# A change to a kernel

A Trainium2 kernel in raw Bass. Each change is traced through the code before it is run; then its result is given, and at the end why.

## The inputs

From the reference program:

~~~python
kernel_name = 'mk_metaformer_d1_conv_nchw256_r2_3d605d'
~~~

The reference program's inputs, by name, type and shape:

~~~text
x: float32 [16, 128, 32, 32]
L0_conv_m1_Win: float32 [2048, 1024]
L0_conv_m1_convw: float32 [1024, 1, 4]
L0_conv_m1_convb: float32 [1024]
L0_conv_m1_Wx: float32 [68, 1024]
L0_conv_m1_Wdt: float32 [1024, 64]
L0_conv_m1_bdt: float32 [1024]
L0_conv_m1_Alog: float32 [1024, 2]
L0_conv_m1_D: float32 [1024]
L0_conv_m1_Wout: float32 [1024, 1024]
L0_conv_m2_Win: float32 [2048, 1024]
L0_conv_m2_convw: float32 [1024, 1, 4]
L0_conv_m2_convb: float32 [1024]
L0_conv_m2_Wx: float32 [68, 1024]
L0_conv_m2_Wdt: float32 [1024, 64]
L0_conv_m2_bdt: float32 [1024]
L0_conv_m2_Alog: float32 [1024, 2]
L0_conv_m2_D: float32 [1024]
L0_conv_m2_Wout: float32 [1024, 1024]
L0_conv_ln1_g: float32 [1024]
L0_conv_ln1_b: float32 [1024]
L0_conv_ln2_g: float32 [1024]
L0_conv_ln2_b: float32 [1024]
L0_conv_W_mid: float32 [128, 128]
L0_conv_W_spa: float32 [1024, 1024]
L0_conv_b_spa: float32 [1024]
L0_conv_W_res: float32 [128, 128]
L0_ffn_W_gat: float32 [128, 16]
L0_ffn_att_src: float32 [4, 4]
L0_ffn_att_dst: float32 [4, 4]
L0_ffn_b_gat: float32 [16]
L0_ffn_ln_gamma: float32 [16]
L0_ffn_ln_beta: float32 [16]
L0_ffn_W1: float32 [4, 128, 256]
L0_ffn_b1: float32 [4, 256]
L0_ffn_W2: float32 [4, 256, 128]
L0_ffn_b2: float32 [4, 128]
L0_ffn_edge_index: int32 [2, 524288]
~~~

## The kernel

This version passes the check below. Parts that the changes do not touch are left out, as marked.

~~~python
from contextlib import ExitStack
import concourse.bass as bass
from concourse import mybir
ALU = mybir.AluOpType
ACT = mybir.ActivationFunctionType
AX = mybir.AxisListType
F32 = mybir.dt.float32
BF16 = mybir.dt.bfloat16
I32 = mybir.dt.int32
P = 128
LOG_P = 7
B, C, S = 16, 128, 1024
# ... lines 13 to 16 left out
QW = 512
# ... lines 18 to 23 left out
HEADS, EXP = 4, 4
H16 = HEADS * EXP
# ... lines 26 to 38 left out
FR = 64
LOG_FR = 6
# ... lines 41 to 44 left out
WIDE = 2 * FR
WINDOW = P + FR
ROW = H16 + 2 * HEADS
TR = 256
SUMS = HEADS * (EXP + 1)
OUTS = SUMS + HEADS
class Chain:
    def __init__(self, eng, sem, base=0):
        self.eng, self.sem, self.base, self.n = eng, sem, base, 0
# ... lines 54 to 117 left out
def sort_places(plan):
    stages, groups = {}, {}
    tick, turn, last = 0, 0, None
# ... lines 121 to 125 left out
    for n, (kind, _, _) in enumerate(plan):
# ... lines 127 to 144 left out
def program(nc, a, stop=99):
# ... lines 146 to 148 left out
    def sem(name):
        return ctx.enter_context(nc.semaphore(name))
# ... lines 151 to 153 left out
    with ctx:
# ... lines 155 to 162 left out
        def wait_apart(eng, *waits):
            for sem_, n in waits:
                eng.wait_ge(sem_, n)
            eng.sem_inc(s_passed, 1)
# ... lines 167 to 186 left out
        one_f = big[:, 8 * FR:8 * FR + WIDE]
        at = 8 * FR + WIDE
# ... lines 189 to 192 left out
        def merge(v, ck, y, width, work, hop_k):
            merge_k = [work[:, n * WIDE:(n + 1) * WIDE] for n in range(2)]
            kept = work[:, 2 * WIDE:4 * WIDE].rearrange("p (x f) -> p x f", x=2)
            half_k = work[:, 4 * WIDE:5 * WIDE + 1].bitcast(I32)
            drop = work[:, 5 * WIDE + 1:6 * WIDE + 2]
            n_drop = merge_k[0]
            edge_f = work[:, 6 * WIDE + 2:6 * WIDE + 2 + FR]
            node_i = work[:, 3 * WIDE:3 * WIDE + FR].bitcast(I32)
            loop_k = work[:, 3 * WIDE + FR:4 * WIDE].bitcast(I32)
            node_x = work[:, 0:FR + 1].bitcast(I32)
            edge_i = work[:, WIDE:WIDE + FR].bitcast(I32)
            v.tensor_copy(lo_at[:, y], next_lo)
            v.memset(half_k[:, WIDE:WIDE + 1], 0)
# ... lines 206 to 210 left out
            for to, op in ((merge_k[0][:, 0:FR], ALU.min), (merge_k[0][:, FR:WIDE], ALU.max)):
# ... lines 212 to 214 left out
            for n, b in enumerate(range(LOG_FR - 1, -1, -1)):
# ... lines 216 to 222 left out
            ck(v.tensor_scalar(half_k[:, 0:WIDE], merged, KEY_LAST, None, ALU.logical_shift_right))
            v.tensor_scalar(odd, half_k[:, 0:WIDE], 1, None, ALU.bitwise_and)
            ck(v.scalar_tensor_tensor(out=next_one, in0=half_k[:, 0:WIDE], scalar=1.0, in1=half_k[:, 1:WIDE + 1],
                                      op0=ALU.add, op1=ALU.is_equal))
            ck(v.tensor_tensor(drop[:, 1:WIDE + 1], next_one, odd, ALU.is_gt))
            yield
            ck(v.tensor_tensor_scan(n_drop[:], one_f, drop[:, 0:WIDE], 0.0, ALU.mult, ALU.add))
# ... lines 230 to 232 left out
            for b in range(LOG_FR):
                d = 1 << b
                ck(v.tensor_scalar(hop_k, kept_i[:, 1], b, 1, ALU.logical_shift_right, ALU.bitwise_and), wait_apart)
                ck(v.copy_predicated(kept[:, :, 0:WIDE - d], hop_k[:, d:WIDE].unsqueeze(1)
                                     .to_broadcast([P, 2, WIDE - d]), kept[:, :, d:WIDE]))
# ... lines 238 to 255 left out
            v.sem_inc(s_idx, 1)
# ... lines 257 to 263 left out
        turns = [n for n, step in enumerate(plan) if step[0] == TURN]
# ... lines 265 to 272 left out
        with ExitStack() as st, nc.Block() as block:
# ... lines 274 to 413 left out
            firsts_at = {(e, (1, 2, 4, 2)[n % 4]): n for n, e in enumerate(ends)}
            roots_at = {(e + (n % 4 == 2), (1, 2, 0, 2)[n % 4]): n for n, e in enumerate(ends)}
            seconds_at = {(e + (n % 4 > 0), (3, 0, 2, 0)[n % 4]): n for n, e in enumerate(ends)}
            mids_at = {(e + 1 + (n % 4 == 2), (3, 6, 3, 6)[n % 4]): n for n, e in enumerate(ends[:B])}
            outs_at = {e + 1 + (n % 4 == 2): n for n, e in enumerate(ends)}
            rests_at = {e - (n % 4 != 2): n for n, e in enumerate(ends) if n >= B}
# ... lines 420 to 423 left out
            first_hop = big[:, big_at:big_at + WIDE].bitcast(I32)
# ... lines 425 to 436 left out
            w_att = zst_f[:, 832:832 + 2 * H16].rearrange("p (n h e) -> p n h e", n=2, h=HEADS)
            att = zst_f[:, 896:896 + 2 * H16].rearrange("p (n x) -> p n x", n=2)
# ... lines 439 to 441 left out
            def _(sp):
# ... lines 443 to 477 left out
                def store_rows(b):
                    if 0 <= b < B:
                        sp.wait_ge(s_row, b + 1)
                        with nc.allow_non_contiguous_dma(reason="a row of the table to a node"):
# ... lines 482 to 530 left out
                for t in range(STEPS):
# ... lines 532 to 584 left out
                    if t == SEARCH - 1:
                        sp.wait_ge(s_cmp, done_at[-1])
                        with nc.allow_non_contiguous_dma(reason="one key of a row"):
# ... lines 588 to 598 left out
                    if t == SEARCH + 5:
                        sp.wait_ge(s_len, 1)
                        with nc.allow_non_contiguous_dma(reason="three places of a row"):
# ... lines 602 to 608 left out
                    if t == TOK_AT - 2:
# ... lines 610 to 613 left out
                        sp.dma_start(w_row[:, 0:H16], a["W_gat"]).then_inc(s_tw, 16)
                        for n, name in enumerate(("att_src", "att_dst")):
# ... lines 616 to 685 left out
            def _(t_):
# ... lines 687 to 729 left out
                def spread(s, b):
                    t_.wait_ge(s_dte, dt_use(KC * s, b))
                    t_.matmul(dt_ps[:], ident[0:XD, DTR + b:DTR + b + 1].to_broadcast([XD, P]), dbl[:],
# ... lines 733 to 785 left out
                for b in range(B):
                    t_.wait_ge(s_xs, b + 1)
                    t_.wait_ge(s_pa, b)
                    for h in range(HALF):
# ... lines 790 to 792 left out
                        last = t_.matmul(out_ps[:, 2 + h], ident[0:1, 0:1].to_broadcast([1, P]), b_spa[:, h * QW:(h + 1) * QW],
# ... lines 794 to 849 left out
            def _(s_):
# ... lines 851 to 894 left out
                def softplus(j):
# ... lines 896 to 903 left out
                    s_.activation(soft[x], soft[x], ACT.Exp, scale=-1.0).then_inc(s_ach, 1)
                def decay(j):
                    x, m, jj = j % 2, layer(j // KC), j % KC
                    s_.wait_ge(s_dt, j + 1)
                    for i, d in enumerate((dec0, dec1)):
                        last = s_.activation(d[x], soft[x], ACT.Exp, scale=rate[:, m, jj, i:i + 1])
# ... lines 910 to 967 left out
                s_.activation(rate[:], rate[:], ACT.Exp).then_inc(s_rate, 1)
# ... lines 969 to 1037 left out
            def _(v):
# ... lines 1039 to 1232 left out
                for t in range(STEPS):
# ... lines 1234 to 1236 left out
                    norms((t, 0))
                    early(t)
                    conv(t)
                    norms((t, 1))
                    early(t)
                    tick((t, 0))
                    table_rows(t - TOK_AT - 2)
                    tokens_first(t - TOK_AT)
                    scan(t - SCAN_AT - 1, t - TOK_AT)
                    early(t)
                    norms((t, 2))
                    early(t)
                    tick((t, 1))
                    norms((t, 3))
                    early(t)
                    step_size(t - SCAN_AT)
                    tick((t, 2))
                    for q in range(TICKS, max(EARLY_TICKS)):
                        tick((t, q))
                    norms((t, 4))
                    early(t)
                    if t == SEARCH:
                        v.wait_ge(s_first, 32)
                        for y in range(3):
                            op = v.tensor_scalar(before[:, y], firsts, bounds[:, y:y + 1], None, ALU.is_lt)
                        ck(op)
                        ck(v.tensor_reduce(n_rows[:], before, AX.X, ALU.add))
                        ck(v.tensor_scalar(row_f[:], n_rows[:], -1.0, 0.0, ALU.add, ALU.max))
                        v.tensor_copy(row_i[:], row_f[:]).then_inc(s_rowi, 1)
                    if t == SEARCH + 2:
                        v.wait_ge(s_rows, 32)
                        rows_before(0)
                        v.sem_inc(s_rowi, 1)
                        rows_before(1)
                    if t == SEARCH + 3:
                        v.wait_ge(s_rows, 48)
                        rows_before(2)
                        ck(v.scalar_tensor_tensor(out=ends_f[:], in0=row_f[:], scalar=float(KF), in1=n_in[:],
                                                  op0=ALU.mult, op1=ALU.add))
                        v.sem_inc(s_len, 1)
                        v.tensor_copy(row_pos[:], ends_f[:, 0:1])
                        ck(v.tensor_copy(b_pos[:], ends_f[:, 1:2]))
                        v.tensor_copy(key_at[:], row_pos[:]).then_inc(s_at, 1)
                        v.tensor_copy(b_at[:], b_pos[:])
                    if t == SEARCH + 6:
                        v.wait_ge(s_lend, 48)
                        ends = len_row.rearrange("x o p -> x (o p)")
                        ck(v.tensor_tensor(len_f, ends[:, 2 * P:3 * P], ends[:, P:2 * P], ALU.subtract))
                        ck(v.tensor_reduce(b_over[:], len_f, AX.X, ALU.max))
                        ck(v.tensor_scalar(b_over[:], b_over[:], float(FR - 1 - FIRST_LAST), float(FR), ALU.add, ALU.max))
                        ck(v.tensor_copy(lists_i[:], b_over[:]))
                        ck(v.tensor_scalar(lists_i[:], lists_i[:], LOG_FR, None, ALU.logical_shift_right))
                        v.sem_inc(s_rnd, 1)
                        v.wait_ge(s_tw, 48)
                        for n in range(2):
                            op = v.tensor_tensor(w_att[:, n].rearrange("p h e -> p (h e)"), w_row[:, 0:H16], att[:, n, :],
                                                 ALU.mult)
                        ck(op)
                        v.tensor_reduce(w_row[:, H16:ROW].rearrange("p (n h) -> p n h", n=2), w_att, AX.X,
                                        ALU.add).then_inc(s_wt, 1)
        ys = sb("ys", [P, SLOTS, EXP, QW], F32)
        y_d = scr["y"]
        n_last = sb("n_last", [P, BINS], F32)
        dst_n = sb("dst_n", [P, BINS, HEADS], F32)
        row_last = sb("row_last", [P, ROW], F32)
        s_gc = sem("s_gc")
        s_last = sem("s_last")
        s_more = sem("s_more")
        s_list = sem("s_list")
        s_got = [sem("s_got0"), sem("s_got1")]
        s_mch = sem("s_mch")
# ... lines 1308 to 1313 stand in the diff
        s_free = sem("s_free")
        s_turned = sem("s_turned")
        s_copied = sem("s_copied")
        s_under = sem("s_under")
        s_mw = sem("s_mw")
        s_hid = sem("s_hid")
        s_gelu = sem("s_gelu")
        s_yp = sem("s_yp")
        s_yc = sem("s_yc")
        s_yst = [sem(f"s_yst{n}") for n in range(SLOTS)]
        s_rem = sem("s_rem")
        s_remd = sem("s_remd")
        s_count = sem("s_count")
        s_mine = sem("s_mine")
        s_pre = sem("s_pre")
        s_appended = sem("s_appended")
        s_sums = sem("s_sums")
        at = 3 * EXP * QW
        found = tokens[:, at:at + BINS * OUTS].rearrange("p (n x) -> p n x", x=OUTS)
        at += BINS * OUTS
        rows_n = tokens[:, at:at + BINS * ROW].rearrange("p (n x) -> p n x", x=ROW)
        spare_ring = tokens[:, at:at + EXP * QW]
        at += BINS * ROW
        more = tokens[:, at:at + BINS * SUMS].rearrange("p (n h e) -> p n h e", h=HEADS, e=EXP + 1)
        at += BINS * SUMS
        two = tokens[:, at:at + 2 * BINS * HEADS].rearrange("p (x n h) -> p x n h", x=2, h=HEADS)
        at += 2 * BINS * HEADS
        base = tokens[:, at:at + BINS * HEADS].rearrange("p (n h) -> p n h", h=HEADS)
        with ExitStack() as st, nc.Block() as block:
            F1 = FR + 1
            work = sb("work", [P, BINS // 8 * FR], F32, st)
            same = work[:].rearrange("p (n f) -> p n f", f=FR)
            first_n = sb("first_n", [P, HEADS, WINDOW], F32, st)
            rem = sb("rem", [P, 1], F32, st)
            rem_row = sb("rem_row", [1, P], F32, st)
            slots_f = sb("slots_f", [1, 1], F32, st)
            slots_i = sb("slots_i", [1, 1], I32, st)
            of_last = sb("of_last", [P, HEADS, EXP], F32, st)
            sum_at = sb("sum_at", [P, 1], F32, st)
            sum_cap = sb("sum_cap", [P, 1], F32, st)
            out_at = sb("out_at", [P, 2, 1], I32, st)
            b_first = sb("b_first", [P, FIRST_LAST + 1], I32, st)
            b_k = sb("b_k", [P, FR], I32, st)
            place_f = sb("place_f", [P, BINS], F32, st)
            list_at = sb("list_at", [P, 1], F32, st)
            n_nodes = sb("n_nodes", [P, 1], F32, st)
            b_node = sb("b_node", [P, BINS], I32, st)
            follows = sb("follows", [P, FR], F32, st)
            got = big[:, big_at:big_at + 2 * FR * ROW].rearrange("p (y f x) -> p y f x", f=FR, x=ROW)
            big_at += 2 * FR * ROW
            by_value = big[:, big_at:big_at + (H16 + HEADS) * FR].rearrange("p (x f) -> p x f", f=FR)
            big_at += (H16 + HEADS) * FR
            hold0 = sb("hold0", [P, HEADS, F1], F32, st)
            hold1 = sb("hold1", [P, HEADS, F1], F32, st)
            a_dst = sb("a_dst", [P, HEADS, F1], F32, st)
            sink = sb("sink", [P, HEADS, F1], F32, st)
            logit = sb("logit", [P, HEADS, F1], F32, st)
            peak = sb("peak", [P, HEADS, F1], F32, st)
            fall = sb("fall", [P, HEADS, FR], F32, st)
            under = sb("under", [P, HEADS, FR], F32, st)
            n_same = under[:].rearrange("p h f -> p (h f)")[:, 0:BINS]
            keep_ps = ps("keep_ps", [P, 3 * QW], F32, st)
            keep = keep_ps[:, 0:SUMS * F1].rearrange("p (h e f) -> p h e f", h=HEADS, e=EXP + 1)
            add = sb("add", [P, HEADS, EXP + 1, F1], F32, st)
            run = sb("run", [P, OUTS, F1], F32, st)
            dist_f = sb("dist_f", [P, FR], F32, st)
            dist = sb("dist", [P, FR], I32, st)
            hop_ps = ps("hop_ps", [P, QW], I32, st)
            hop = hop_ps[:, 0:LOG_FR * FR].rearrange("p (b f) -> p b f", f=FR)
            b_mark = hop_ps[:, LOG_FR * FR:QW]
            hop_n = keep_ps[:, SUMS * F1 + WIDE:SUMS * F1 + WIDE + LOG_2FR].bitcast(I32)
            of_last_n = got.rearrange("p y f x -> p (y f x)")[:, 0:BINS * H16]\
                .rearrange("p (n h e) -> p n h e", h=HEADS, e=EXP)
            sums = big[:, big_at:big_at + 2 * FR * OUTS].rearrange("p (y f x) -> p y f x", f=FR, x=OUTS)
            big_at += 2 * FR * OUTS
            w1 = big[:, big_at:big_at + EXP * D2].rearrange("p (e f) -> p e f", e=EXP)
            big_at += EXP * D2
            w2 = big[:, big_at:big_at + EXP * FH * P].rearrange("p (e f d) -> p e f d", e=EXP, f=FH)
            big_at += EXP * FH * P
            b1 = sb("b1", [P, EXP, FH], F32, st)
            b2 = sb("b2", [1, EXP, P], F32, st)
            hid = big[:, big_at:big_at + 2 * FH * QW].rearrange("p (x f n) -> p x f n", x=2, f=FH)
            big_at += 2 * FH * QW
            hid_ps = ps("hid_ps", [P, FH, QW], F32, st)
            y_ps = ps("y_ps", [P, 2, QW], F32, st)
            add_r = add[:].rearrange("p h e f -> p (h e) f")
# ... lines 1400 to 1406 stand in the diff
            def rounds(eng):
                return eng.value_load(rounds_i[0:1, 0:1], min_val=1, max_val=(NE + P + 2 * FD) // (2 * FD))
            def lists(eng):
                return eng.value_load(lists_i[0:1, 0:1], min_val=1, max_val=NE // FR)
            @block.sync
            def _(sp):
                sp.dma_start(w1, a["W1"].rearrange("e d f -> d e f")).then_inc(s_mw, 16)
                sp.dma_start(w2, a["W2"].rearrange("e (f p) d -> p e f d", p=P)).then_inc(s_mw, 16)
                with nc.allow_non_contiguous_dma(reason="small parameters, one to a partition"):
                    sp.dma_start(b1[:], a["b1"].rearrange("e (f p) -> p e f", p=P)).then_inc(s_mw, 16)
                sp.dma_start(b2[:], a["b2"].rearrange("(o e) d -> o e d", o=1)).then_inc(s_mw, 16)
                with nc.allow_non_contiguous_dma(reason="four columns of the table"):
                    sp.dma_start(dst_n[:], tab_d[:, H16 + HEADS:ROW].rearrange("(p n) h -> p n h", p=P)).then_inc(s_mw, 16)
                sp.dma_start(row_last[:], tab_d[M - 1:M, :].partition_broadcast(P)
                             .rearrange("p o n -> p (o n)")).then_inc(s_mw, 16)
                for g in range(NQ_ALL - SLOTS):
                    sp.wait_ge(s_yc, EXP * (g + 1))
                    sp.dma_start(y_d[g], ys[:, g % SLOTS].rearrange("p e n -> p (e n)")).then_inc(s_yst[g % SLOTS], 16)
                sp.wait_ge(s_rem, 1)
                with nc.allow_non_contiguous_dma(reason="a number of each partition"):
                    sp.dma_start(len_d[0:1, :].rearrange("o p -> p o"), rem[:]).then_inc(s_remd, 16)
                sp.wait_ge(s_remd, 16)
                sp.dma_start(rem_row[:], len_d[0:1, :]).then_inc(s_remd, 16)
                for n in range(SLOTS):
                    sp.wait_ge(s_yst[n], 16 * len(range(n, NQ_ALL - SLOTS, SLOTS)))
                sp.wait_ge(s_mw, 96)
                sp.wait_ge(s_yp, NQ_ALL * EXP)
                sp.dma_start(rows_n, tab_d[:, :].rearrange("(p n) x -> p n x", p=P)).then_inc(s_mine, 16)
                sp.wait_ge(s_appended, 1)
                sp.dma_start(found, sums_d[:, :].rearrange("(p r) x -> p r x", p=P)[:, 1:P + 1, :]).then_inc(s_sums, 16)
                for used in first_sems:
                    sp.sem_clear(used)
            @block.tensor
            def _(t):
                def hidden(n):
                    if n < NQ_ALL * EXP:
                        g, e = divmod(n, EXP)
                        if n:
                            t.wait_ge(s_gelu, n)
                        for f in range(FH):
                            last = t.matmul(hid_ps[:, f], w1[:, e, f * P:(f + 1) * P],
                                            tokens[:, g * QW:(g + 1) * QW], start=True, stop=True)
                        last.then_inc(s_hid, 1)
                t.wait_ge(s_mw, 96)
                hidden(0)
                for n in range(NQ_ALL * EXP):
                    e = n % EXP
                    hidden(n + 1)
                    if n >= 2:
                        t.wait_ge(s_yc, n - 1)
                    t.matmul(y_ps[:, n % 2], ident[0:1, 0:1].to_broadcast([1, P]),
                             b2[:, e, :].unsqueeze(1).to_broadcast([1, QW // P, P]), start=True, stop=False)
                    t.wait_ge(s_gelu, n + 1)
                    for c in range(QW // P):
                        for f in range(FH):
                            last = t.matmul(y_ps[:, n % 2, c * P:(c + 1) * P], hid[:, n % 2, f, c * P:(c + 1) * P],
                                            w2[:, e, f, :], start=False,
                                            stop=(c == QW // P - 1 and f == FH - 1))
                    last.then_inc(s_yp, 1)
            @block.gpsimd
            def _(g):
                g.iota(sum_cap[:], pattern=[[0, 1]], base=TR - FR, channel_multiplier=TR,
                       allow_small_or_imprecise_dtypes=True).then_inc(s_gc, 1)
                def load_keys():
                    g.indirect_dma_start(edge_k, None, sorted_d[:, :],
                                         bass.IndirectOffsetOnAxis(ap=key_at[:, 0:1], axis=0)).then_inc(s_key, 16)
                def load_first_last():
                    g.indirect_dma_start(b_first[:, 0:FIRST_LAST], None, sorted_d[:, :],
                                         bass.IndirectOffsetOnAxis(ap=b_at[:, 0:1], axis=0)).then_inc(s_last, 16)
                def load_last():
# ... lines 1477 to 1496 left out
                g.memset(run[:].rearrange("p x f -> p (x f)")[:, FIRST_LAST:OUTS * F1], 0.0)
# ... lines 1498 to 1502 left out
                g.sem_inc(s_free, 1)
                def more_lists():
                    with g.Fori(0, lists(g)):
                        g.wait_ge(s_more, 1)
                        g.sem_clear(s_more)
                        load_last()
                def pair(first, begin=False):
                    for y in range(2):
                        g.wait_ge(s_idx, 1)
                        g.sem_clear(s_idx)
# ... lines 1513 to 1517 left out
                        g.sem_clear(s_block)
# ... lines 1519 to 1528 left out
                g.sem_inc(s_appended, 1)
            @block.vector
            def _(v):
                def merged(ck, r, y, width):
                    v.wait_ge(s_key, 16 * r + 16)
                    for _ in merge(v, ck, y, width, work, hop_k):
                        pass
                def count(ck, keys):
                    part = BINS // 8
                    key = keys.bitcast(F32).unsqueeze(1).to_broadcast([P, part, FR])
                    for n in range(0, BINS, part):
                        mark = b_mark[:, n:n + part].bitcast(F32).unsqueeze(2).to_broadcast([P, part, FR])
# ... lines 1541 to 1543 left out
                def count_first(ck):
# ... lines 1545 to 1572 left out
                    v.tensor_scalar(bit, here, -1.0, 1.0, ALU.mult, ALU.add)
                    ck(v.tensor_scalar(word[0], list_w[:, 0:BINS], NO_NODE - (1 << LOG_LIST), None, ALU.bitwise_and))
                    ck(v.tensor_tensor(word[0], word[0], far, ALU.bitwise_or))
                    ck(v.copy_predicated(word[0], bit, gone), wait_apart)
                    for n, b in enumerate(range(LOG_P - 1, -1, -1)):
                        d = 1 << b
                        old, new = word[n % 2], word[(n + 1) % 2]
                        v.tensor_copy(new, old)
                        ck(v.tensor_scalar(bit, old, b, 1, ALU.logical_shift_right, ALU.bitwise_and))
                        ck(v.copy_predicated(new, bit, gone), wait_apart)
                        ck(v.copy_predicated(new[:, d:BINS], bit[:, 0:BINS - d], old[:, 0:BINS - d]), wait_apart)
                    last = word[LOG_P % 2]
                    v.tensor_scalar(far, last, NODE_AT, None, ALU.logical_shift_right)
                    ck(v.tensor_scalar(bit, last, LOG_LIST, (1 << LOG_LIST) - 1, ALU.logical_shift_right, ALU.bitwise_and))
                    ck(v.tensor_tensor(here, far, place_f[:], ALU.is_equal))
                    ck(v.tensor_tensor(node_f, here, bit, ALU.mult))
                    ck(v.tensor_tensor_scan(far_f, node_f, node_f, 0.0, ALU.max, ALU.max))
                    v.tensor_copy(n_last[:, 0:1], far_f[:, 0:1])
                    ck(v.tensor_tensor(n_last[:, 1:BINS], far_f[:, 1:BINS], far_f[:, 0:BINS - 1], ALU.subtract))
                def count_more():
                    with v.Fori(0, lists(v)) as i:
                        ck = Chain(v, s_list)
                        ck(v.tensor_scalar(b_pos[:], b_pos[:], float(FR), float(NE), ALU.add, ALU.min))
                        ck(v.tensor_copy(b_at[:], b_pos[:]))
                        v.sem_inc(s_more, 1)
                        v.wait_ge(s_last, 16 * i + 32)
                        count(ck, b_k[:])
                        v.sem_clear(s_list)
                def spread(x, n):
                    return x.unsqueeze(1).to_broadcast([P, n, FR])
                def compute(ck, y, n):
                    row = by_value
                    start = starts[:, y]
                    v.tensor_scalar(hold0[:, :, 1:F1], spread(start, HEADS), -1.0, 1.0, ALU.mult, ALU.add)
                    ck(v.tensor_scalar(follows[:], start, -1.0, 1.0, ALU.mult, ALU.add))
                    v.tensor_scalar(sink[:, :, 1:F1], spread(start, HEADS), -BIG, None, ALU.mult)
                    ck(v.tensor_tensor_scan(dist_f[:], one_f[:, 0:FR], follows[:], 0.0, ALU.mult, ALU.add))
                    ck(v.tensor_tensor(dist[:], dist_f[:], start, ALU.mult))
                    for b in range(LOG_FR):
                        d = 1 << b
                        ck(v.tensor_scalar(hop[:, b], dist[:], b, 1, ALU.logical_shift_right, ALU.bitwise_and), wait_apart)
                        if b + 1 < LOG_FR:
                            ck(v.copy_predicated(dist[:, 0:FR - d], hop[:, b, d:FR], dist[:, d:FR]))
                    old = first_n[:, :, 0:FR]
                    for b in range(LOG_FR - 1, -1, -1):
                        d = 1 << b
                        new = (under, fall)[b % 2][:]
                        ck(v.tensor_copy(new, old), wait_apart)
                        ck(v.copy_predicated(new[:, :, d:FR], hop[:, b, d:FR].unsqueeze(1).to_broadcast([P, HEADS, FR - d]),
                                             old[:, :, 0:FR - d]))
                        old = new
                    for b in range(LOG_2FR):
                        last = v.tensor_scalar(hop_n[:, b:b + 1], n_start_i[:, y], b, 1, ALU.logical_shift_right,
                                               ALU.bitwise_and)
                    ck(v.tensor_tensor(hold1[:, :, 1:F1], old, spread(start, HEADS), ALU.mult))
                    ck(v.tensor_tensor(hold1[:, :, 1:F1], hold1[:, :, 1:F1], spread(dummy[:, y], HEADS), ALU.add))
                    ck(v.tensor_tensor_scan(flat(a_dst), flat(hold0), flat(hold1), 0.0, ALU.mult, ALU.add), wait_apart)
                    for b in range(LOG_2FR):
                        d = 1 << b
                        ck(v.copy_predicated(first_n[:, :, 0:WINDOW - d], hop_n[:, b:b + 1].unsqueeze(2)
                                             .to_broadcast([P, HEADS, WINDOW - d]), first_n[:, :, d:WINDOW]), wait_apart)
                    v.wait_ge(s_turned, 1)
                    v.sem_clear(s_turned)
                    ck(v.tensor_tensor(logit[:, :, 1:F1], row[:, H16:H16 + HEADS], a_dst[:, :, 1:F1], ALU.add))
                    ck(v.scalar_tensor_tensor(out=logit[:, :, 1:F1], in0=logit[:, :, 1:F1], scalar=0.2,
                                              in1=logit[:, :, 1:F1], op0=ALU.mult, op1=ALU.max))
                    ck(v.tensor_tensor_scan(flat(peak), flat(sink), flat(logit), 0.0, ALU.add, ALU.max))
                    v.tensor_tensor(under[:], logit[:, :, 1:F1], peak[:, :, 1:F1], ALU.subtract).then_inc(s_under, 1)
                    ck(v.tensor_tensor(fall[:], peak[:, :, 0:FR], peak[:, :, 1:F1], ALU.subtract))
                    v.scalar_tensor_tensor(out=fall[:], in0=fall[:], scalar=0.0, in1=sink[:, :, 1:F1], op0=ALU.min,
# ... lines 1643 to 1650 stand in the diff
                    v.sem_clear(s_free)
                    v.tensor_copy(run[:, SUMS:OUTS, 0:FR], peak[:, :, 0:FR])
                    ck(v.tensor_tensor_scan(run[:, 0:SUMS].rearrange("p x f -> p (x f)"), keep_r.rearrange("p x f -> p (x f)"),
                                            add_r.rearrange("p x f -> p (x f)"), 0.0, ALU.mult, ALU.add),
                       wait_apart)
                    for b in range(LOG_FR):
                        d = 1 << b
                        ck(v.copy_predicated(run[:, :, 0:FR - d], hop[:, b, d:FR].unsqueeze(1)
                                             .to_broadcast([P, OUTS, FR - d]), run[:, :, d:FR]), wait_apart)
                    ck(v.tensor_scalar(out_at[:, y], lo_at[:, y], bin_f[:, 0:1], sum_cap[:, 0:1], ALU.add, ALU.min))
                    v.sem_inc(s_packed, 1)
                    v.tensor_copy(logit[:, :, 0:1], peak[:, :, n:n + 1])
                    v.tensor_copy(add_r[:, :, 0:1], run[:, 0:SUMS, n:n + 1])
                    ck(v.tensor_copy(hold1[:, :, 0:1], a_dst[:, :, n:n + 1]))
                v.memset(keep_ps[:], 0.0)
                v.wait_ge(s_gc, 1)
                ck = Chain(v, s_mch)
                v.tensor_copy(out_at[:, 1], sum_cap[:])
                v.wait_ge(s_mw, 96)
                v.memset(first_n[:, :, P:WINDOW], 0.0)
                ck(v.tensor_copy(first_n[:, :, 0:P].rearrange("p h n -> p n h"), dst_n[:]))
                v.wait_ge(s_gc, 2)
                ck(v.tensor_scalar(b_mark, b_node[:], KEY_LAST, LAST_KEY, ALU.logical_shift_left, ALU.bitwise_or))
                ck(v.tensor_scalar(b_pos[:], b_pos[:], float(FIRST_LAST - FR), None, ALU.add))
                v.sem_clear(s_mch)
                def loop_rounds(ck):
                    v.wait_ge(s_remd, 32)
                    ck(v.tensor_reduce(slots_f[:], rem_row[:], AX.X, ALU.max))
                    ck(v.tensor_scalar(slots_f[:], slots_f[:], float(2 * FD), float(2 * FD), ALU.add, ALU.max))
                    ck(v.tensor_copy(slots_i[:], slots_f[:]))
                    ck(v.tensor_scalar(slots_i[:], slots_i[:], LOG_GROUP, None, ALU.logical_shift_right))
                    ck(v.tensor_scalar(slots_i[:], slots_i[:], THIRD, None, ALU.mult))
                    ck(v.tensor_scalar(rounds_i[:], slots_i[:], 16, None, ALU.logical_shift_right))
                    v.sem_inc(s_count, 1)
                def own_and_last(ck):
                    v.wait_ge(s_mine, 16)
                    v.tensor_copy(of_last[:], row_last[:, 0:H16].rearrange("p (h e) -> p h e", e=EXP))
                    nodes, four = [P, BINS, HEADS], [P, BINS, HEADS, EXP]
                    a_src, to_dst = rows_n[:, :, H16:H16 + HEADS], rows_n[:, :, H16 + HEADS:ROW]
                    v.tensor_scalar(base, n_last[:].unsqueeze(2).to_broadcast(nodes), 0.0, -BIG, ALU.is_equal, ALU.mult)
                    v.tensor_tensor(two[:, 0], to_dst, a_src, ALU.add)
                    ck(v.tensor_tensor(two[:, 1], to_dst, row_last[:, H16:H16 + HEADS].unsqueeze(1).to_broadcast(nodes),
                                       ALU.add))
                    ck(v.scalar_tensor_tensor(out=two, in0=two, scalar=0.2, in1=two, op0=ALU.mult, op1=ALU.max))
                    ck(v.tensor_tensor(two[:, 1], two[:, 1], base, ALU.add))
                    ck(v.tensor_tensor(base, two[:, 0], two[:, 1], ALU.max))
                    ck(v.tensor_tensor(two, two, base.unsqueeze(1).to_broadcast([P, 2, BINS, HEADS]), ALU.subtract))
                    v.sem_inc(s_pre, 1)
                    v.wait_ge(s_pre, 2)
                    v.tensor_tensor(more[:, :, :, 0:EXP], rows_n[:, :, 0:H16].rearrange("p n (h e) -> p n h e", e=EXP),
                                    two[:, 0].unsqueeze(3).to_broadcast(four), ALU.mult)
                    ck(v.tensor_tensor(two[:, 1], two[:, 1], n_last[:].unsqueeze(2).to_broadcast(nodes), ALU.mult))
                    v.tensor_tensor(more[:, :, :, EXP:EXP + 1].rearrange("p n h o -> p n (h o)"), two[:, 0], two[:, 1], ALU.add)
                    ck(v.tensor_tensor(of_last_n, of_last[:].unsqueeze(1).to_broadcast(four),
                                       two[:, 1].unsqueeze(3).to_broadcast(four), ALU.mult))
                    ck(v.tensor_tensor(more[:, :, :, 0:EXP], more[:, :, :, 0:EXP], of_last_n, ALU.add))
                def pair(r, first):
                    ck = Chain(v, s_mch)
                    for y in range(2):
                        if first:
                            turn = r + y + 1 == 2 * PAIRS
                            merged(ck, r + y + 1, 1 - y, FD if turn else FR)
                            if r + y + 2 == 2 * PAIRS:
                                ck(v.scalar_tensor_tensor(out=rem[:], in0=next_lo, scalar=-1.0, in1=lo_cap,
                                                          op0=ALU.mult, op1=ALU.add))
                                ck(v.tensor_tensor(rem[:], rem[:], end_at[:], ALU.add))
                                ck(v.tensor_tensor(rem[:], rem[:], row_pos[:], ALU.subtract))
                                v.sem_inc(s_rem, 1)
                            if r + y == 0:
                                v.wait_ge(s_last, 16)
                                count_first(ck)
                                count_more()
                            if turn:
                                loop_rounds(ck)
                        else:
                            merged(ck, r + y + 1, 1 - y, FD)
                        compute(ck, y, FR if first else FD)
                    v.sem_clear(s_mch)
                for i in range(PAIRS):
                    pair(2 * i, True)
                v.wait_ge(s_count, 1)
                with v.Fori(0, rounds(v)) as i:
                    pair(2 * i + 2 * PAIRS, False)
                own_and_last(Chain(v, s_mch))
            @block.scalar
            def _(s):
                def outcome(n):
                    if 0 <= n < NQ_ALL * EXP:
                        g, e = divmod(n, EXP)
                        if g >= SLOTS and not e:
                            s.wait_ge(s_yst[g % SLOTS], 16 * (g // SLOTS))
                        s.wait_ge(s_yp, n + 1)
                        s.activation(ys[:, g % SLOTS, e], y_ps[:, n % 2], ACT.Copy).then_inc(s_yc, 1)
                def expert(n):
                    e = n % EXP
                    s.wait_ge(s_hid, n + 1)
                    if n >= 2:
                        s.wait_ge(s_yp, n - 1)
                    for f in range(FH):
                        op = s.activation(hid[:, n % 2, f], hid_ps[:, f], ACT.Gelu, bias=b1[:, e, f:f + 1])
                    op.then_inc(s_gelu, 1)
                    outcome(n - 1)
                s.wait_ge(s_mw, 96)
                s.wait_ge(s_gc, 2)
                def pair(i, work=(), got_before=0):
                    for y in range(2):
                        mine = list(work[y]) if work else []
                        wait_apart(s, (s_got[y], 16 * FR * i + 16 * FR if work else 16 * FD * i + got_before))
                        s.activation(by_value, got[:, y, :, 0:H16 + HEADS].rearrange("p f x -> p x f"), ACT.Copy).then_inc(s_turned, 1)
                        for n in mine[0:1]:
# ... lines 1761 to 1769 stand in the diff
                            expert(n)
                        s.wait_ge(s_packed, 1)
                        s.sem_clear(s_packed)
                        wait_apart(s, (s_app, 16 * (2 * i + y) + 16))
                        s.activation(sums[:, y], run[:, :, 0:FR].rearrange("p x f -> p f x"),
                                     ACT.Copy).then_inc(s_copied, 1)
                        s.wait_ge(s_copied, 1)
                        s.sem_clear(s_copied)
                        s.sem_inc(s_block, 1)
                        s.sem_inc(s_free, 1)
                        for n in mine[3:]:
                            expert(n)
                share = [NQ_ALL * EXP * r // (2 * PAIRS) for r in range(2 * PAIRS + 1)]
                for i in range(PAIRS):
                    pair(i, [range(share[r], share[r + 1]) for r in (2 * i, 2 * i + 1)])
                outcome(NQ_ALL * EXP - 1)
                s.wait_ge(s_count, 1)
                with s.Fori(0, rounds(s)) as i:
                    pair(i + PAIRS, (), 16 * FR * PAIRS + 16 * FD - 16 * FD * PAIRS)
                s.wait_ge(s_pre, 1)
                s.activation(two, two, ACT.Exp).then_inc(s_pre, 1)
        stage.close()
        s_nw = sem("s_nw")
        s_lead = sem("s_lead")
        s_nch = sem("s_nch")
        s_nv = sem("s_nv")
        s_na = sem("s_na")
        s_gt = sem("s_gt")
        s_dv = sem("s_dv")
        s_da = sem("s_da")
        s_first2 = sem("s_first2")
        s_mix = sem("s_mix")
        s_fin = sem("s_fin")
        s_cent = sem("s_cent")
        s_ring = [sem(f"s_ring{n}") for n in range(SLOTS + AHEAD)]
        s_xg = [sem(f"s_xg{n}") for n in range(RES)]
        s_out = [sem(f"s_out{n}") for n in range(4)]
        s_four = sem("s_four")
        with ExitStack() as st, nc.Block() as block:
            ahead = big[:, 0:(AHEAD - 4) * EXP * QW].rearrange("p (x n) -> p x n", n=EXP * QW)
            rings = [tokens[:, n * EXP * QW:(n + 1) * EXP * QW] for n in range(3)] + [spare_ring]
            rings += [ahead[:, n] for n in range(AHEAD - 4)]
            rings = [ys[:, g % SLOTS].rearrange("p e n -> p (e n)") for g in range(NQ_ALL - SLOTS, NQ_ALL)] + rings
            order = list(range(NQ_ALL - SLOTS, NQ_ALL)) + list(range(NQ_ALL - SLOTS))
            R = len(rings)
            x2g = big[:, 2 * KC * QW:].rearrange("p (x n) -> p x n", n=QW)
            g_tok = sb("g_tok", [P, EXP, BINS], F32, st)
            g_ps = ps("g_ps", [P, EXP, BINS], F32, st)
            out_ps = ps("comb_ps", [P, 2, QW], F32, st)
            out = a["out"].rearrange("b c h w -> b c (h w)")
            total = found[:, :, 0:SUMS].rearrange("p n (h e) -> p n h e", e=EXP + 1)
            top = found[:, :, SUMS:OUTS]
            many = sb("many", [P, BINS, HEADS], F32, st)
            below = sb("below", [P, 2, BINS, HEADS], F32, st)
            agg2 = more.rearrange("p n h e -> p (n h e)")[:, 0:BINS * H16].rearrange("p (n x) -> p n x", x=H16)
            gates = sb("gates", [P, BINS, EXP], F32, st)
            by_expert = sb("by_expert", [P, EXP, BINS], F32, st)
            agg = sb("agg", [P, BINS, HEADS, EXP], F32, st)
            rec = sb("rec", [P, BINS, HEADS], F32, st)
            vec = [sb(f"vec{i}", [P, BINS], F32, st) for i in range(3)]
            rank = sb("rank", [P, BINS, EXP], F32, st)
            beats = sb("beats", [P, BINS, EXP - 1], F32, st)
            score = sb("score", [P, BINS, EXP], F32, st)
            e_score = sb("e_score", [P, BINS, EXP], F32, st)
            params = sb("params", [P, 3, H16], F32, st)
            shift = sb("shift", [P, EXP], F32, st)
            agg_f = agg[:].rearrange("p n h e -> p n (h e)")
            wide = [P, BINS, H16]
            found_f = found.rearrange("p n x -> p (n x)")
            by_gamma = found_f[:, 0:BINS * H16].rearrange("p (n x) -> p n x", x=H16)
            pairs = agg_f.rearrange("p n x -> p (n x)")[:, 0:BINS * H16 // 2].rearrange("p (n x) -> p n x", x=H16 // 2)
# ... lines 1841 to 1845 left out
            def _(sp):
                for i, name in enumerate(("b_gat", "ln_gamma", "ln_beta")):
# ... lines 1848 to 1891 left out
            def _(s):
                s.wait_ge(s_lead, 1)
                s.activation(below[:], below[:], ACT.Exp).then_inc(s_lead, 1)
# ... lines 1895 to 1897 left out
                s.activation(vec[1][:], vec[0][:], ACT.Sqrt, bias=eps5[:, 0:1], scale=1.0 / H16).then_inc(s_na, 1)
                s.wait_ge(s_nv, 2)
                s.activation(e_score[:], e_score[:], ACT.Exp).then_inc(s_na, 1)
# ... lines 1901 to 1917 left out
            def _(v):
                ck = Chain(v, s_nch)
                def spread(x, n):
                    return x.unsqueeze(2).to_broadcast([P, BINS, n])
                def param(i):
                    return params[:, i, :].unsqueeze(1).to_broadcast(wide)
# ... lines 1924 to 1936 left out
                v.tensor_tensor(total, total, below[:, 0].unsqueeze(3).to_broadcast(five), ALU.mult)
                ck(v.tensor_tensor(more, more, below[:, 1].unsqueeze(3).to_broadcast(five), ALU.mult))
# ... lines 1939 to 1942 left out
                ck(v.tensor_tensor(agg[:], total[:, :, :, 0:EXP],
                                   rec[:].unsqueeze(3).to_broadcast([P, BINS, HEADS, EXP]), ALU.mult))
                ck(v.tensor_tensor(agg_f, agg_f, param(0), ALU.add))
                ck(v.tensor_reduce(vec[0][:], agg_f, AX.X, ALU.add))
                ck(v.tensor_scalar(vec[0][:], vec[0][:], 1.0 / H16, None, ALU.mult))
                v.tensor_tensor(agg_f, agg_f, spread(vec[0][:], H16), ALU.subtract).then_inc(s_cent, 1)
# ... lines 1949 to 1952 left out
                v.sem_inc(s_nv, 1)
                ck.wait(mark)
                ck(v.tensor_tensor(pairs, by_gamma[:, :, 0:H16 // 2], by_gamma[:, :, H16 // 2:H16], ALU.add))
# ... lines 1956 to 1959 left out
                ck(v.tensor_tensor(score[:], score[:], shift[:].unsqueeze(1).to_broadcast([P, BINS, EXP]), ALU.add))
                ck(v.tensor_reduce(vec[0][:], score[:], AX.X, ALU.max))
                ck(v.tensor_tensor(e_score[:], score[:], spread(vec[0][:], EXP), ALU.subtract))
                v.sem_inc(s_nv, 1)
# ... lines 1964 to 1975 left out
                def fourths(q):
                    if q < NQ_ALL:
# ... lines 1978 to 1983 left out
                        v.tensor_tensor(fourth[:, q % 2].rearrange("p (c d) -> p c d", d=P), y[:, 3],
                                        g_tok[:, 3, j:j + CH].unsqueeze(2).to_broadcast([P, CH, P]),
# ... lines 1986 to 2041 left out
~~~

## The check

Each version is built for the chip and then run in the instruction-level simulator with its race detector on. The run must end, and the outputs must be finite and agree with the reference within bounds. A version can fail by a data race, a semaphore race, a deadlock, NaN or inf, wrong values, a read of memory that it has not written, or a refusal by the build. The simulator fills memory that was never written with NaN and refuses most reads of bytes that still belong to an earlier tile.

## Change 1, to the kernel above

~~~diff
--- before.py
+++ after.py
@@ -1308,6 +1308,7 @@
         s_fall = sem("s_fall")
         s_fell = sem("s_fell")
         s_w = sem("s_w")
+        s_added = sem("s_added")
         s_packed = sem("s_packed")
         s_block = sem("s_block")
         s_app = sem("s_app")
@@ -1400,7 +1401,9 @@
             keep_r = keep.rearrange("p h e f -> p (h e) f")
             def flat(x):
                 return x[:].rearrange("p h f -> p (h f)")
-            hop_k = keep_ps[:, SUMS * F1:SUMS * F1 + WIDE].bitcast(I32)
+            hop_k = hop_ps[:, 0:WIDE]
+            of_edge = [b_mark.bitcast(F32), keep_ps[:, SUMS * F1:SUMS * F1 + WIDE]]
+            of_edge = [x.rearrange("p (h f) -> p h f", f=FR) for x in of_edge]
             list_w = run[:].rearrange("p x f -> p (x f)")[:, 0:FIRST_LAST].bitcast(I32)
             list_f = sums[:, 0].rearrange("p f x -> p (f x)")[:, 0:FIRST_LAST + 1]
             list_i = list_f.bitcast(I32)
@@ -1643,8 +1646,13 @@
                                            op1=ALU.add).then_inc(s_fall, 1)
                     v.wait_ge(s_w, 1)
                     v.sem_clear(s_w)
-                    ck(v.tensor_tensor(add[:, :, 0:EXP, 1:F1], row[:, 0:H16].rearrange("p (h e) f -> p h e f", e=EXP),
-                                    add[:, :, EXP:EXP + 1, 1:F1].to_broadcast([P, HEADS, EXP, FR]), ALU.mult))
+                    for x, two_heads in enumerate(of_edge):
+                        last = v.tensor_tensor(add[:, 2 * x:2 * x + 2, 0:EXP, 1:F1],
+                                               row[:, x * H16 // 2:(x + 1) * H16 // 2]
+                                               .rearrange("p (h e) f -> p h e f", e=EXP),
+                                               two_heads.unsqueeze(2).to_broadcast([P, 2, EXP, FR]), ALU.mult)
+                    ck(last)
+                    v.sem_inc(s_added, 1)
                     v.wait_ge(s_fell, 1)
                     v.sem_clear(s_fell)
                     v.wait_ge(s_free, 1)
@@ -1761,9 +1769,13 @@
                             expert(n)
                         s.wait_ge(s_under, 1)
                         s.sem_clear(s_under)
-                        s.activation(add[:, :, EXP, 1:F1], under[:], ACT.Exp).then_inc(s_w, 1)
+                        s.activation(of_edge[0], under[:, 0:2], ACT.Exp)
+                        s.activation(of_edge[1], under[:, 2:4], ACT.Exp).then_inc(s_w, 1)
+                        s.activation(add[:, :, EXP, 1:F1], under[:], ACT.Exp)
                         s.wait_ge(s_fall, 1)
                         s.sem_clear(s_fall)
+                        s.wait_ge(s_added, 1)
+                        s.sem_clear(s_added)
                         s.activation(keep[:, :, :, 1:F1], fall[:].unsqueeze(2).to_broadcast([P, HEADS, EXP + 1, FR]),
                                      ACT.Exp).then_inc(s_fell, 1)
                         for n in mine[1:3]:
~~~

### Trace

1. The diff, hunk by hunk.
 - Hunk 1 adds the semaphore `s_added`.
 - Hunk 2 moves `hop_k` from `keep_ps` columns 1300:1428 to `hop_ps[:, 0:WIDE]`. It also names `of_edge[0]` = `b_mark` (`hop_ps` 384:512, as F32) and `of_edge[1]` = `keep_ps` 1300:1428, each viewed as [P, 2, 64].
 - Hunk 3 splits Vector's multiply into `add` in two, each reading one `of_edge`, then does `ck(last)` and `v.sem_inc(s_added, 1)`.
 - Hunk 4 makes ScalarE write both `of_edge` halves (increment of `s_w` on the second), then `add[:, :, EXP, 1:F1]` without an increment. It also adds a wait and clear of `s_added` before the write of `keep`.

2. Shapes and columns. SUMS = 4 * 5 = 20 and F1 = 65, so `keep` fills columns 0:1300 of 1536. WIDE = 128, so `of_edge[1]` is 1300:1428, in the third bank (1024:1536), and `hop_n` begins at 1428. In `hop_ps`, `hop` takes 6 * 64 = 384 columns and `b_mark` the other 128 = 2 * 64. With H16 = 16, the rows are 0:8 for x = 0 and 8:16 for x = 1. Each becomes [P, 2, 4, 64], against `two_heads.unsqueeze(2)` broadcast to [P, 2, 4, 64] and an output of the same shape. Heads 0,1 pair with `under[:, 0:2]` and heads 2,3 with `under[:, 2:4]`. The values are the old ones.

3. Operand legality. Each multiply has one PSUM tensor input (`two_heads`) and one SBUF input (`row`, which is `by_value`). The Trainium skill's PSUM page allows VectorE at most one tensor input from PSUM, so this is legal. ScalarE writes F32 to PSUM, 4-byte elements at aligned starts. `hop_ps` is already I32, so the missing bitcast on `hop_k` changes nothing.

4. Is `b_mark` still needed when `of_edge[0]` overwrites it? It is written once before the rounds and read in `count`. `count_more` calls `count` under `if r + y == 0`, ahead of `compute(ck, y, ...)`; `count_first` is partly left out but sits at the same place. ScalarE's first write follows `s.wait_ge(s_under, 1)`, and Vector raises `s_under` inside that compute, after the counting. For r + y = 1 and later, no printed line reads `b_mark`. Dead by then.

5. Does the moved `hop_k` damage `hop`? It covers `hop[:, 0]` and `hop[:, 1]`. In `pair`, `merged` runs before `compute`, and `compute` rewrites all six planes of `hop` before using them. The last read of `hop` is `ck(v.copy_predicated(run[:, :, 0:FR - d], hop[:, b, d:FR]...), wait_apart)`, which is chained, so the next merge writes after it. Inside merge, each `hop_k` write and predicated copy is chained. In round 0 the merge writes columns 0:128, below `b_mark` at 384, so the marks survive until the count. The same holds in the `Fori` rounds.

6. Bank conflicts while ScalarE writes `of_edge`. After `then_inc(s_under, 1)` Vector runs the subtraction into `fall` and the `scalar_tensor_tensor` on `fall` with `sink`, all SBUF, then `v.wait_ge(s_w, 1)`. Its earlier PSUM accesses (`hop` reads, `hop_n` copies) were waited on through `ck` before the logit arithmetic. So neither the `hop_ps` bank nor the third `keep_ps` bank is shared in that window. TensorE writes only `hid_ps` and `y_ps`.

7. Does `s_w` cover both halves? The increment rides on the second activation. The skill's TensorE page calls ScalarE's queue strict FIFO, and the kernel's `expert` relies on the same form with `op.then_inc(s_gelu, 1)` after a loop over `f`. The first half is complete when Vector passes.

8. Bank conflict while Vector reads `of_edge[1]`: could ScalarE be writing `keep` in the third bank? ScalarE first needs `s.wait_ge(s_added, 1)`. Vector's increment comes after `ck(last)`, whose chained wait covers the second multiply, with the first before it in a FIFO queue. A bare sequencer increment alone would be no completion signal, as the PSUM page warns, but here a completion wait precedes it. This suspicion closes on `ck(last)`.

9. The third activation writes `add[:, :, EXP, 1:F1]` while Vector may write `add[:, ..., 0:EXP, 1:F1]`. Per head, the activation touches plane 4 and the multiplies planes 0 to 3, so no byte is common. Both are SBUF, on separate engine ports. Interleaved extents would matter only if ranges were compared coarsely, which nothing printed shows.

10. Who orders plane 4 before `tensor_tensor_scan(... add_r ...)`? Vector waits `s_fell`, raised on completion of the `keep` activation, later on the same FIFO queue. It also covers the third read of `under`, which Vector next overwrites in the following compute. The previous scan of `add_r` and the copy into its column 0 precede the next `s_under`.

11. Semaphore life of `s_added`. Trip 0: 0 to 1 by Vector, ScalarE passes and clears, then issues `keep` with `s_fell`. Vector's next increment lies beyond its wait on `s_fell`, so it follows the clear. Middle trips and the last `Fori` trip repeat this with value 1. `s_w` is cleared by Vector before `s_added` and the next `s_under`; `s_fall` is raised before Vector waits on `s_w`.

12. Deadlock? Vector: `s_under`, `s_fall`, wait `s_w`, `s_added`, wait `s_fell`. ScalarE: wait `s_under`, `s_w`, wait `s_fall`, wait `s_added`, `s_fell`. Every wait is met by something issued earlier on the other side, with no cycle.

13. Unwritten memory: both `of_edge` views are fully written each trip before being read, and `v.memset(keep_ps[:], 0.0)` still supplies column 0 of `keep`. No allocation grows apart from one semaphore; the total number of semaphores cannot be formed from the printed lines.

14. Weighing. No step found a fault. The riskiest new access is Vector's read of `of_edge[1]` in the bank where ScalarE then writes `keep`, closed by `s.wait_ge(s_added, 1)` behind `ck(last)`. Next is the interleaved write of `add`, disjoint byte by byte. The forecast is that the version passes.

Verdict before the run: it passes the check (chance of passing: 86 in 100).

### Result

The version passed the check.

## Why change 1 passed

A near version failed with a data race:

~~~text
PsumBankConflict: PSUM bank conflict (core 0): DVE READ(keep_ps) and the earlier Activation WRITE(keep_ps) both use PSUM bank 2, partitions 0-31, and nothing orders them: the earlier instruction is Activation instruction #1217 and engine DVE is only synchronized with Activation instructions through #1215.
Prior Instruction I-23610 : ACT Activation out=[dt.float32@keep_ps_set+1:[[1536, 128], [65, 20], [1, 64]]] in=[dt.float32@fall_set:[[256, 128], [64, 4], [0, 5], [1, 64]], 0, 1, 0] func=ActivationFunctionType.Exp  update:S[s_fell]++1
[cut]
~~~

From that version to this one:

~~~diff
--- before.py
+++ after.py
@@ -1309,4 +1309,5 @@
         s_fell = sem("s_fell")
         s_w = sem("s_w")
+        s_added = sem("s_added")
         s_packed = sem("s_packed")
         s_block = sem("s_block")
@@ -1652,4 +1653,5 @@
                                                two_heads.unsqueeze(2).to_broadcast([P, 2, EXP, FR]), ALU.mult)
                     ck(last)
+                    v.sem_inc(s_added, 1)
                     v.wait_ge(s_fell, 1)
                     v.sem_clear(s_fell)
@@ -1773,4 +1775,6 @@
                         s.wait_ge(s_fall, 1)
                         s.sem_clear(s_fall)
+                        s.wait_ge(s_added, 1)
+                        s.sem_clear(s_added)
                         s.activation(keep[:, :, :, 1:F1], fall[:].unsqueeze(2).to_broadcast([P, HEADS, EXP + 1, FR]),
                                      ACT.Exp).then_inc(s_fell, 1)
~~~

The change lets Vector read exponentials from PSUM: `of_edge[1]` is `keep_ps` columns 1300:1428, in the bank holding 1024:1536. ScalarE then writes `keep[:, :, :, 1:F1]`, whose columns run up to 1300, so its tail lies in that same bank. The two share no column, but the checker counts PSUM by bank, and the Trainium skill's PSUM page asks for the same guard by bank and quadrant.

What keeps them apart is `s.wait_ge(s_added, 1)` before the `keep` activation, matched by `v.sem_inc(s_added, 1)` behind `ck(last)`. ScalarE therefore starts `keep` only after both multiplies have completed.

The near version lacks exactly those lines and the semaphore. Its `keep` activation waited only on `s_fall`, which Vector raises before its multiplies. The message names a DVE read of `keep_ps` against the Activation write with output `[[1536, 128], [65, 20], [1, 64]]`, updating `s_fell`, in bank 2. The DVE operand is cut; likely it is the second multiply reading `of_edge[1]`, since Vector waits on `s_fell` before its later scan reads `keep_r`.

On a chip. No chip run of this version is shown, and a pass in the simulator leaves that open.

The trace in hindsight. The forecast was right, for the right cause. Step 8 decided it: it asked whether ScalarE could write `keep` in the third bank while Vector reads `of_edge[1]`, and closed that on the wait for `s_added` behind `ck(last)`. The near version's message confirms this pair. Recounted: 20 * 65 = 1300, 1300 + 128 = 1428, and the third bank is 1024:1536, the message's bank 2. Step 4 rested partly on left-out lines of `count_first`, and step 8 on the body of `Chain`, also left out. The run settles the doubt of step 9 about interleaved writes of `add`, and that of step 13 about the number of semaphores, for this checker and build.

To carry over. When a change makes one engine read a scratch area in PSUM, list every other engine's access, read or write, to that whole bank, not only to those columns, and find the completion wait that orders each one before or after the read.
